# A change to a kernel

A Trainium2 kernel in raw Bass. Each change is traced through the code before it is run; then its result is given, and at the end why.

## The inputs

From the reference program:

~~~python
kernel_name = 'mk_adaln_attn_ffn_d1_seqx_r4_553b1d'
~~~

The reference program's inputs, by name, type and shape:

~~~text
x: float32 [8, 512, 256]
cond_1024: float32 [8, 256]
L0_cond_Wx: float32 [256, 256]
L0_cond_Wh: float32 [256, 256]
L0_cond_b: float32 [256]
L0_attn_A_log: float32 [64]
L0_attn_D: float32 [256]
L0_attn_C_re: float32 [256, 64]
L0_attn_C_im: float32 [256, 64]
L0_attn_log_dt: float32 [256]
L0_cond2_W_f: float32 [256, 256]
L0_cond2_b_f: float32 [256]
L0_cond2_W_i: float32 [256, 256]
L0_cond2_b_i: float32 [256]
L0_cond2_W_h: float32 [256, 256]
L0_cond2_b_h: float32 [256]
L0_ffn_router_w: float32 [256, 16]
L0_ffn_router_b: float32 [16]
L0_ffn_w_gate: float32 [16, 256, 352]
L0_ffn_w_up: float32 [16, 256, 352]
L0_ffn_w_down: float32 [16, 352, 256]
L0_ffn_sw_gate: float32 [256, 352]
L0_ffn_sw_up: float32 [256, 352]
L0_ffn_sw_down: float32 [352, 256]
~~~

## The kernel

This version passes the check below. Parts that the changes do not touch are left out, as marked.

~~~python
from contextlib import ExitStack
import concourse.bass as bass
from concourse import mybir
F32 = mybir.dt.float32
I32 = mybir.dt.int32
BF16 = mybir.dt.bfloat16
F32R = mybir.dt.float32r
ACT = mybir.ActivationFunctionType
ALU = mybir.AluOpType
AX = mybir.AxisListType
P = 128
B, S, D = 8, 512, 256
C = D // P
TB = S // P
R = B * TB
Q = 32
J = P // Q
W = D // J
FILL = 256
G = 8
NST = 64
NH = NST // Q
NG = D // J
CG = 4
NCH = NG // CG
F = 352
FT = [(0, 128), (128, 128), (256, 96)]
NE, K = 16, 2
# ... lines 29 to 41 stand in the diff
HADD = 3
EARLY = 2
def build(nc, x_tok, x_steps, h0_rec, h0_gate, wx_d, wh_d, b_rec_d, a_bc_d, a_q_d, dt_bc_d, dt_q_d, c_q_d, d_k_d,
          gate_w, gate_b, router_w, router_b, sh_gate, sh_up, sh_down, ex_gate, ex_up, ex_down,
# ... lines 46 to 52 stand in the diff
        def sem(name):
            return ctx.enter_context(nc.semaphore(name))
        xtok = sb("xtok", [P, R, D])
        brow = sb("brow", [1, D])
        h0r = sb("h0r", [P, C, B])
        h0g = sb("h0g", [P, C, B])
        a_bc = sb("a_bc", [P, NST])
        a_q = sb("a_q", [P, NH])
        dt_bc = sb("dt_bc", [P, NG, J])
        dt_q = sb("dt_q", [P, NG])
        c_q = sb("c_q", [P, NG, NH])
        d_k = sb("d_k", [P, NCH])
        dta_q = sb("dta_q", [P, NG, NH])
        lam = sb("lam", [P, NG, NH])
        gb = sb("gb", [P, 3, C])
        rw = sb("rw", [P, C, NE])
        rb = sb("rb", [P, NE])
        ident = sb("ident", [P, P])
        consts = sb("consts", [P, 8])
        iota_t = sb("iota_t", [P, P])
        tri = sb("tri", [P, 2, P])
        resets = sb("resets", [P, NE, R])
# ... lines 75 to 81 stand in the diff
        hring = sb("hring", [P, 2 * G, C, B])
        shared = ExitStack()
        wx = shared.enter_context(nc.sbuf_tensor("wx", [P, C, D], F32))
        wh = shared.enter_context(nc.sbuf_tensor("wh", [P, C, D], F32))
        gw = shared.enter_context(nc.sbuf_tensor("gw", [P, 3, C, D], F32))
        big = shared.enter_context(nc.sbuf_tensor("big", [P, R * D], F32))
        uT = big[:, :].rearrange("p (k t b) -> p k t b", k=C, b=B)
        hidT = big[:, :].rearrange("p (c r t) -> p c r t", c=C, t=P)
        tok = shared.enter_context(nc.sbuf_tensor("tok", [P, R * DX], F32))
        u_tok = tok[:, 0:R * D].rearrange("p (g j r) -> p g j r", j=J, r=R)
        hid_tok = tok[:, :].rearrange("p (r d) -> p r d", d=DX)
        mid = shared.enter_context(nc.sbuf_tensor("mid", [P, R * D], F32))
        x1T = mid[:, :].rearrange("p (c r t) -> p c r t", c=C, t=P)
        blank = mid[:, 0:CT * DX].rearrange("p (t d) -> p t d", t=CT)
# ... lines 96 to 110 left out
        ust = part(8192, [2, CG, J, R])
        stt = part(9216, [2, CG * NH, R])
        xc = part(9728, [2, CG * NH, R])
        ysb = part(10240, [2, CG, P])
        ctmp = part(11264, [CG * NH, B])
        cblk = part(11328, [CG, NH, J])
        ksb = part(11392, [P])
        gbuf = part(0, [2, 8, 512])
        rt = part(0, [14, R * NE])
        sm = part(7168, [16, R])
        idx = arena[:, 7680:7680 + 4 * R].bitcast(I32).rearrange("p (k r) -> p k r", k=4)
        wt = part(7808, [2, R])
        lgT = part(8000, [2, 512])
        sw = part(9100, [EW])
# ... lines 125 to 148 stand in the diff
        sact_lo = place("sact_lo", [P, 3, 512])
        sh_hi, sh_lo = (sh_hi0, sh_hi1), (sh_lo0, sh_lo1)
        taken.close()
        taken = ctx
        place("weights_old", [P, OLD], F32)
        eact_hi = place("eact_hi", [P, 3, CAP])
        eact_lo = place("eact_lo", [P, 3, CAP])
        ew_lo1 = place("ew_lo1", [P, EW])
        place("big_rest", [P, R * D - 6 * CAP - EW], F32)
        ew_hi = place("ew_hi", [P, 2, EW])
        ew_lo0 = place("ew_lo0", [P, EW])
        place("tok_rest", [P, R * DX - 3 * EW], F32)
        place("mid_front", [P, XG], F32)
        xgT_hi = place("xgT_hi", [P, C, CAP])
        xgT_lo = place("xgT_lo", [P, C, CAP])
        place("mid_rest", [P, R * D - XG - 2 * C * CAP], F32)
        place("arena_all", [P, 11776], F32)
        ew_lo = (ew_lo0, ew_lo1)
        gate_of = lambda w: w[:, 0:C * F].rearrange("p (c f) -> p c f", c=C)
        up_of = lambda w: w[:, C * F:2 * C * F].rearrange("p (c f) -> p c f", c=C)
        down_of = lambda w: w[:, 2 * C * F:EW].rearrange("p (f d) -> p f d", f=3)
        swg, swu, swd = gate_of(sw), up_of(sw), down_of(sw)
        ps = ctx.enter_context(nc.psum_tensor("ps", [P, 8, 512], F32))
        names = """s_first s_const s_x s_ps0 s_zero s_dtm s_dta s_lam s_kq s_kqe s_kc s_kmm s_kev s_sum s_zt s_h s_xdone s_hist
# ... lines 173 to 199 stand in the diff
            return pair, 2 + pair
        def sums_at(group, t):
            return ps[:, 2 * group + t % 2, t // 2 * W:(t // 2 + 1) * W]
        def u_out(engine, copy, half, done):
            for n in range(half, 2 * C * TB, 2):
                tb, k, bq = n // (2 * C), n // 2 % C, n % 2
                engine.wait_ge(s_utr, n + 1)
                for j in range(J):
                    last = copy(u_tok[:, Q * k:Q * k + Q, j, :].rearrange("p g (b t) -> p g b t", t=TB)[:, :, 4 * bq:4 * bq + 4, tb],
                                ps[:, 2 + n % 4, :].rearrange("p (b j g) -> p j g b", b=4, j=J)[:, j])
                last.then_inc(done, 1)
        @block.sync
        def _(sp):
            sp.dma_start(xst[:, 0], x_steps[0]).then_inc(s_xs[0], 16)
            for dst, src in first:
                sp.dma_start(dst[:], src).then_inc(s_first, 16)
# ... lines 216 to 222 stand in the diff
            def ahead(i, z):
                sp.wait_ge(s_xdone, 2 * i + z + 1)
                sp.dma_start(xst[:, z], x_steps[bass.ds(2 * i + 2 + z, 1)].rearrange("o p k t b -> (o p) k t b")).then_inc(s_xs[z], 16)
            with sp.Fori(0, NCH) as i:
                for z in range(2):
                    ahead(i, z)
# ... lines 229 to 235 stand in the diff
                sp.dma_start(xtok[:, bass.ds(i * (R // PIECES) - NCH * (R // PIECES), R // PIECES)], x_tok[:, bass.ds(i * (R // PIECES) - NCH * (R // PIECES), R // PIECES)]).then_inc(s_x, 16)
                for e in range(NE // PIECES):
                    sp.dma_start(slots_in[bass.ds(i * (NE // PIECES * CAP) + (e * CAP - NCH * NE // PIECES * CAP), CAP)].rearrange("(p t) d -> p (t d)", p=P), blank.rearrange("p t d -> p (t d)")).then_inc(s_zf, 16)
            with sp.Fori(NCH + PIECES, S // G // 2 - 1) as i:
                for z in range(2):
                    ahead(i, z)
            for dst, src in late:
                sp.dma_start(dst[:], src).then_inc(s_late, 16)
            sp.wait_ge(s_kst, 16 + 16 * CG * NCH)
            kt = bass.AP(k_pad.tensor, 1, [[1, P], [2 * P * NG, J], [2 * P, NG], [1, P]])
            def toeplitz(z, chunk):
                for g in range(CG):
                    sp.dma_start(tp[:, z, g, :, 0:P], kt[:, :, bass.ds(chunk * CG + g, 1), :].rearrange("p j o t -> p j (o t)")).then_inc(s_t0[z], 16)
            for z in range(2):
                toeplitz(z, z)
            with sp.Fori(1, NCH // 2) as i:
# ... lines 252 to 254 left out
            sp.wait_ge(s_x1, NCH)
            sp.dma_start(swg, sh_gate).then_inc(s_sw, 16)
            sp.dma_start(swu, sh_up).then_inc(s_sw, 16)
            sp.dma_start(swd, sh_down).then_inc(s_sw, 16)
            def weights(z, e):
                sp.dma_start(gate_of(ew[:, z]), ex_gate[bass.ds(e, 1)].rearrange("o p c f -> (o p) c f")).then_inc(s_ew[z], 16)
                sp.dma_start(up_of(ew[:, z]), ex_up[bass.ds(e, 1)].rearrange("o p c f -> (o p) c f")).then_inc(s_ew[z], 16)
                sp.dma_start(down_of(ew[:, z]), ex_down[bass.ds(e, 1)].rearrange("o p c f -> (o p) c f")).then_inc(s_ew[z], 16)
            def inputs(z, e):
                sp.dma_start(xg[:, z], slots_in[bass.ds(e * CAP, CAP)].rearrange("(t p) d -> p t d", p=P)).then_inc(s_xg[z], 16)
# ... lines 265 to 273 stand in the diff
                    sp.wait_ge(s_dest, 2 * i + z + 1)
                    inputs(z, 2 * i + z + 2)
                    sp.wait_ge(s_wlo, 2 * i + z + 1)
# ... lines 277 to 295 stand in the diff
            def power_args(z, chunk):
# ... lines 297 to 302 stand in the diff
            def keep(i, half):
                group = hring[:, G * half:G * half + G][:, ::-1].rearrange("p t k b -> p k t b")
                pool.wait_ge(s_zero, 1)
                pool.wait_ge(s_h, 4 * G * i + 2 * G * half + 2 * G + 2)
                pool.tensor_tensor(uT[:, :, bass.ds(i * (-2 * G) + (S - G - G * half), G), :], group, zeros, ALU.add).then_inc(s_hist, 1)
            with pool.Fori(0, NCH - 1) as i:
                keep(i, 0)
                pool.wait_ge(s_zero, 1)
# ... lines 311 to 313 left out
            for half in range(2):
                keep(NCH - 1, half)
            pool.wait_ge(s_kmm, NCH)
# ... lines 317 to 321 left out
            with pool.Fori(NCH, S // G // 2) as i:
                for half in range(2):
                    keep(i, half)
            def conv_args(s, z):
                pool.wait_ge(s_zero, 1)
                pool.wait_ge(s_tmm, s + 1)
                power_args(z, s + 2)
                pool.wait_ge(s_zero, 1)
                pool.wait_ge(s_qmm, 2 * s + 2)
                decay_args(z, s + 2, s_qa)
            with pool.Fori(0, NCH // 2 - 1) as i:
                for z in range(2):
                    conv_args(2 * i + z, z)
            def gate_products(n, b, z):
                v = lambda m: gbuf[:, z, m]
                started = not isinstance(n, int)
                pool.wait_ge(s_zero, 1)
                pool.wait_ge(s_r, n + 1)
                pool.tensor_tensor(v(4), v(0), v(2), ALU.mult).then_inc(s_ap, 1)
                if started:
                    pool.wait_ge(s_zero, 1)
                    pool.wait_ge(s_cs, n - 1)
                pool.tensor_tensor(v(5), v(1), v(2), ALU.mult).then_inc(s_ip, 1)
                pool.wait_ge(s_zero, 1)
                pool.wait_ge(s_ip, n + 1)
                pool.wait_ge(s_fic, 3 * n + 3)
                pool.tensor_tensor(v(5), v(5), v(3), ALU.mult).then_inc(s_new, 1)
# ... lines 349 to 352 left out
            def scaled_new(n, z):
                pool.wait_ge(s_zero, 1)
                pool.wait_ge(s_q, n + 1)
                pool.wait_ge(s_new, n + 1)
                pool.tensor_tensor(gbuf[:, z, 5], gbuf[:, z, 5], gbuf[:, z, 7], ALU.mult).then_inc(s_w, 1)
            def hidden_sum(n, b, z):
                pool.wait_ge(s_zero, 1)
                pool.wait_ge(s_cs, n + 1)
                pool.tensor_tensor(hidT[:, z, bass.ds(TB * b, TB), :].rearrange("p r t -> p (r t)"), gbuf[:, z, 7], gbuf[:, z, 6], ALU.add).then_inc(s_hid, 1)
# ... lines 362 to 369 left out
            def add_hidden(b):
                for c in range(C):
                    pool.wait_ge(s_hev, 2 * b + c + 1)
                    pool.tensor_tensor(xtok[:, 4 * b:4 * b + 4, c * P:(c + 1) * P], xtok[:, 4 * b:4 * b + 4, c * P:(c + 1) * P],
                                       hid_tok[:, 4 * b:4 * b + 4, c * P:(c + 1) * P], ALU.add).then_inc(s_hadd, 1)
            def early_products(b):
                for f, (f0, fw) in enumerate(FT):
# ... lines 377 to 379 left out
                    pool.tensor_tensor(sact3[0:fw, f], early_sil[0:fw, f], early_up[0:fw, f], ALU.mult).then_inc(s_sact, 1)
            early_products(0)
            add_hidden(0)
            pool.wait_ge(s_swhi, 1)
            pool.wait_ge(s_gmm, 2 * B)
            pool.tensor_tensor(sw_lo[:], sw, sw_hi[:].bitcast(F32), ALU.subtract).then_inc(s_swlo, 1)
            early_products(1)
            for b in range(1, HADD):
# ... lines 388 to 399 stand in the diff
            def weights_lo(i, z, wait):
                pool.wait_ge(s_zero, 1)
                pool.wait_ge(s_whi, 2 * i + z + 1)
                if wait:
                    pool.wait_ge(s_edn, 10 * i + 5 * z - 5)
                pool.tensor_tensor(ew_lo[z][:], ew[:, z], ew_hi[:, z].bitcast(F32), ALU.subtract).then_inc(s_wlo, 1)
            def expert(i, z, first, more):
                pool.wait_ge(s_xg[z], 16 * i + 16)
# ... lines 408 to 425 stand in the diff
        def _(pe):
            pe.wait_ge(s_ps0, 1)
            pe.wait_ge(s_zero, 1)
            zero16 = zero[:].bitcast(BF16)
            def keep_up(columns):
                nc.tensor.matmul(ps[:, 6, 0:columns], zero16[:, 0:P], zero16[:, 0:columns], start=True, stop=True)
            def kernel_sums(piece):
                half, h = piece // NH, piece % NH
# ... lines 434 to 478 left out
            IT = S // G // 2
            with pe.Fori(0, NCH) as i:
                for bank in range(2):
                    steps(i, bank, True, True)
            with pe.Fori(NCH, IT - 1) as i:
# ... lines 484 to 488 left out
            pe.wait_ge(s_late, LATE)
            n = 0
            for tb in range(TB):
                for k in range(C):
                    for bq in range(2):
                        if n >= 4:
                            pe.wait_ge((s_uev, s_uea)[n % 2], (n - 4) // 2 + 1)
                        for b in range(4):
                            last = nc.tensor.transpose(ps[:, 2 + n % 4, b * P:(b + 1) * P], uT[:, k, S - (tb + 1) * P:S - tb * P, 4 * bq + b], ident[:])
# ... lines 498 to 544 left out
            with pe.Fori(2, NCH // 2) as i:
# ... lines 546 to 549 left out
            carried(NCH - 1, 1)
            by_time(NCH - 2, 0, True)
            by_time(NCH - 1, 1, True)
            def x1_turned(b):
                for c in range(C):
# ... lines 555 to 558 left out
                    for tb in range(TB):
                        last = nc.tensor.transpose(ps[:, 6 + c, tb * P:(tb + 1) * P], xtok[:, 4 * b + tb, c * P:(c + 1) * P], ident[:])
                    last.then_inc(s_x1tr, 1)
            def hid_turned(b):
                pe.wait_ge(s_hid, 2 * b + 2)
                for c in range(C):
# ... lines 565 to 568 left out
                    for tb in range(TB):
                        last = nc.tensor.transpose(ps[:, 6 + c, tb * P:(tb + 1) * P], hidT[:, c, 4 * b + tb, :], ident[:])
                    last.then_inc(s_htr, 1)
            pe.wait_ge(s_x1, NCH)
# ... lines 573 to 601 left out
            def shared_down(b):
# ... lines 603 to 606 left out
                if b >= 1:
                    pe.wait_ge(s_sacc, b)
# ... lines 609 to 641 left out
            def inputs_turned(i, z, units):
                pe.wait_ge(s_xg[z], 16 * i + 16)
                for u in units:
                    if u == 2:
                        pe.wait_ge(s_xev, 6 * i + 3 * z + 1)
                    for c, t, bank, at in TURNS[u]:
                        last = nc.tensor.transpose(ps[:, bank, at * P:(at + 1) * P], xg[:, z, t, c * P:(c + 1) * P], ident[:])
                    last.then_inc(s_xtr, 1)
# ... lines 650 to 673 left out
            def expert(i, z, first, more):
                pe.wait_ge(s_xev, 6 * i + 3 * z + 3)
                pe.wait_ge(s_wlo, 2 * i + z + 1)
                for m in range(6):
                    hf, f = m // 3, m % 3
                    f0, fw = FT[f]
                    if not (first and m < 2):
                        pe.wait_ge(s_eact, 12 * i + 6 * z + m - 1)
# ... lines 682 to 686 left out
                    last.then_inc(s_emm, 1)
                if more:
                    inputs_turned(i + z, 1 - z, (0, 1))
                for t in range(CT):
                    pe.wait_ge(s_elo, 12 * i + 6 * z + (3 if (t + 1) * P <= HALF else 6))
                    if not (first and t < 2):
                        pe.wait_ge(s_eev, 10 * i + 5 * z + t - 1)
# ... lines 694 to 696 left out
                    last.then_inc(s_edn, 1)
# ... lines 698 to 708 left out
        def _(act):
# ... lines 710 to 713 left out
            nc.scalar.activation(dt_bc[:], dt_bc[:], ACT.Exp).then_inc(s_dtm, 1)
            nc.scalar.activation(dt_q[:], dt_q[:], ACT.Exp).then_inc(s_dtm, 1)
            act.wait_ge(s_dta, 1)
            nc.scalar.activation(lam[:], dta_q[:], ACT.Exp, scale=-float(P)).then_inc(s_lam, 1)
            def steps(i, kernel, conv=False):
                for n in range(2 * G):
# ... lines 720 to 724 left out
                    if kernel and 2 <= n < 2 + CG * NH:
                        if n == 2:
                            act.wait_ge(s_kq, i + 1)
                        last = nc.scalar.activation(qx[:, 0, n - 2], qx[:, 0, n - 2], ACT.Exp, scale=-1.0)
# ... lines 729 to 732 left out
            with act.Fori(0, NCH) as i:
                steps(i, True)
            def first_args(n):
# ... lines 736 to 739 left out
                if decay:
                    last = nc.scalar.activation(qx[:, z, NH * g:NH * g + NH], qx[:, z, NH * g:NH * g + NH], ACT.Exp, scale=-1.0)
                else:
                    last = nc.scalar.activation(tp[:, z, g, :, P:P + NST], tp[:, z, g, :, P:P + NST], ACT.Exp, scale=consts[:, 4:5])
                if g == CG - 1:
                    last.then_inc(s_qe if decay else s_pe, 1)
            with act.Fori(NCH, S // G // 2 - 1) as i:
                steps(i, False)
            steps(S // G // 2 - 1, False, True)
            u_out(act, lambda to, v: nc.scalar.activation(to, v, ACT.Copy), 1, s_uea)
            def powers(s, z):
                act.wait_ge(s_pa, s + 1)
                nc.scalar.activation(tp[:, z, :, :, P:P + NST], tp[:, z, :, :, P:P + NST], ACT.Exp, scale=consts[:, 4:5]).then_inc(s_pe, 1)
            def decays(s, z):
                act.wait_ge(s_qa, s + 1)
                nc.scalar.activation(qx[:, z], qx[:, z], ACT.Exp, scale=-1.0).then_inc(s_qe, 1)
            def sums_out(s, z, hb, wait):
# ... lines 757 to 759 left out
                nc.scalar.activation(ysb[:, z, 2 * hb:2 * hb + 2], ps[:, 2 * z + hb, 0:2 * (P + NST)].rearrange("p (g t) -> p g t", g=2)[:, :, 0:P], ACT.Copy).then_inc(s_y, 1)
# ... lines 761 to 765 left out
            with act.Fori(1, NCH // 2 - 1) as i:
# ... lines 767 to 771 left out
            for z in range(2):
                for hb in range(2):
                    sums_out(NCH - 2 + z, z, hb, True)
            act.preload_act_table(ACT.Sigmoid)
            def x1_out(b):
                for c in range(C):
                    act.wait_ge(s_zero, 1)
                    act.wait_ge(s_x1tr, 2 * b + c + 1)
                    nc.scalar.activation(x1T[:, c, bass.ds(TB * b, TB), :], ps[:, 6 + c, :].rearrange("p (r t) -> p r t", r=TB), ACT.Copy).then_inc(s_x1ev, 1)
# ... lines 781 to 786 left out
            def hid_out(b):
                for c in range(C):
                    act.wait_ge(s_zero, 1)
                    act.wait_ge(s_htr, 2 * b + c + 1)
                    nc.scalar.activation(hid_tok[:, bass.ds(TB * b, TB), c * P:(c + 1) * P], ps[:, 6 + c, :].rearrange("p (r d) -> p r d", r=TB), ACT.Copy).then_inc(s_hev, 1)
# ... lines 792 to 805 left out
            nc.scalar.activation(sw_hi[:], sw, ACT.Copy).then_inc(s_swhi, 1)
# ... lines 807 to 809 left out
            def shared_silu(nf):
# ... lines 811 to 821 left out
                nc.scalar.activation(early_up[0:fw, nf % 3], ps[0:fw, up, :], ACT.Copy).then_inc(s_ssil, 1)
# ... lines 823 to 827 left out
            nc.scalar.activation(lgT, ps[:, 4:6, :], ACT.Copy).then_inc(s_lge, 1)
# ... lines 829 to 832 left out
            def weights_hi(i, z, parts):
                if 0 in parts:
                    act.wait_ge(s_ew[z], 48 * i + 48)
                for p in parts:
                    at = (gate_of, up_of, down_of)[p]
                    last = nc.scalar.activation(at(ew_hi[:, z]), at(ew[:, z]), ACT.Copy)
                if 2 in parts:
                    last.then_inc(s_whi, 1)
            def inputs_hi(i, z, units):
                for u in units:
                    act.wait_ge(s_xtr, 6 * i + 3 * z + u + 1)
                    c, t, bank, at = TURNS[u][0]
                    n = len(TURNS[u])
                    if u < 2:
                        ins = nc.scalar.activation(xgT_hi[:, u, 0:n * P], ps[:, bank, 0:n * P], ACT.Copy)
                    else:
                        ins = nc.scalar.activation(xgT_hi[:, :, t * P:(t + 1) * P], ps[:, bank, at * P:(at + n) * P].rearrange("p (c t) -> p c t", c=C), ACT.Copy)
                    ins.then_inc(s_xhi, 1)
            def expert(i, z, first, more):
                def product_hi(m):
                    hf, f = m // 3, m % 3
                    fw = FT[f][1]
                    act.wait_ge(s_eact, 12 * i + 6 * z + m + 1)
# ... lines 856 to 864 stand in the diff
                    if not (first and m < 2):
                        act.wait_ge(s_eact, 12 * i + 6 * z + m - 1)
                    nc.scalar.activation(esil[0:fw, m % 2], ps[0:fw, m % 2, 0:HALF], ACT.Silu).then_inc(s_esil, 1)
                    if m >= 1:
                        product_hi(m - 1)
                    if more and 1 <= m <= 3:
                        weights_hi(i + z, 1 - z, (m - 1,))
                product_hi(5)
                if more:
                    inputs_hi(i + z, 1 - z, (0, 1))
                for t in range(CT):
# ... lines 876 to 878 left out
            def shared_hidden_hi(b):
                if b == EARLY + 1:
                    act.wait_ge(s_sact, 3 * EARLY)
                nc.scalar.activation(sh_hi[b % 2][:], hidT[:, :, 4 * b:4 * b + 4, :].rearrange("p c r t -> p c (r t)"), ACT.Copy).then_inc(s_shhi, 1)
            def shared_product_hi(nf):
# ... lines 884 to 888 left out
                nc.scalar.activation(sact_hi[0:fw, f], ssil[0:fw, nf % 2], ACT.Copy).then_inc(s_sahi, 1)
# ... lines 890 to 900 left out
            act.wait_ge(s_sc, 16 * R * K)
# ... lines 902 to 911 left out
        def _(dve):
# ... lines 913 to 923 left out
            nc.vector.tensor_tensor(dta_q[:], dt_q[:].unsqueeze(2).to_broadcast([P, NG, NH]), a_q[:].unsqueeze(1).to_broadcast([P, NG, NH]), ALU.mult).then_inc(s_dta, 1)
            def kernel_states(i):
                c = c_q[:, bass.ds(CG * i, CG), :].rearrange("p g h -> p (g h)")
                nc.vector.tensor_tensor(cblk.rearrange("p g h j -> p (g h) j"), c.unsqueeze(2).to_broadcast([P, CG * NH, J]), consts[:, 0:J].unsqueeze(1).to_broadcast([P, CG * NH, J]), ALU.mult).then_inc(s_kc, 1)
            def kernel_out(i):
                dve.wait_ge(s_kmm, i + 1)
                dve.wait_ge(s_kst, 16 * CG * i + 16)
                nc.vector.tensor_scalar(ksb[:, 1:P], ps[:, 4, 1:P], 1.0, None, ALU.mult)
                nc.vector.tensor_tensor(ksb[:, 0:1], ps[:, 4, 0:1], d_k[:, bass.ds(i, 1)], ALU.add).then_inc(s_kev, 1)
            IT = S // G // 2
# ... lines 934 to 945 left out
            with dve.Fori(0, NCH) as i:
                steps(i, True)
            with dve.Fori(NCH, IT) as i:
                steps(i, False)
            u_out(dve, lambda to, v: nc.vector.tensor_copy(to, v), 0, s_uev)
            def states(z, chunk):
                nc.vector.tensor_scalar(ust[:, z].rearrange("p g j r -> p (g j r)"), u_tok[:, bass.ds(CG * chunk, CG)].rearrange("p g j r -> p (g j r)"), 1.0, None, ALU.mult).then_inc(s_ust, 1)
            def carry(chunk, z):
# ... lines 954 to 958 left out
                sv = stt[:, z].rearrange("p n (b t) -> p n b t", t=TB)
                lv = lam[:, bass.ds(CG * chunk, CG), :].rearrange("p g h -> p (g h)").unsqueeze(2).to_broadcast([P, CG * NH, B])
                for tb in range(1, TB - 1):
                    link(nc.vector.tensor_tensor(ctmp, sv[:, :, :, tb - 1], lv, ALU.mult))
                    link(nc.vector.tensor_tensor(sv[:, :, :, tb], sv[:, :, :, tb], ctmp, ALU.add))
                cv = c_q[:, bass.ds(CG * chunk, CG), :].rearrange("p g h -> p (g h)").unsqueeze(2).unsqueeze(3).to_broadcast([P, CG * NH, B, TB - 1])
                nc.vector.tensor_tensor(xc[:, z].rearrange("p n (b t) -> p n b t", t=TB)[:, :, :, 1:TB], sv[:, :, :, 0:TB - 1], cv, ALU.mult).then_inc(s_xc, 1)
            def add_x(chunk, z):
                dve.wait_ge(s_ytr, chunk + 1)
                for j in range(J):
                    xv = xtok[:, :, bass.ds(NG * j + CG * chunk, CG)].rearrange("p r g -> p g r")
                    last = nc.vector.tensor_tensor(xv, ps[:, 4 + z, :].rearrange("p (g j r) -> p j g r", g=CG, j=J)[:, j], xv, ALU.add)
# ... lines 971 to 982 left out
            with dve.Fori(1, NCH // 2 - 1) as i:
# ... lines 984 to 988 left out
            chain[0] = base + PER * (NCH - 2)
            for z in range(2):
                carry(NCH - 2 + z, z)
                add_x(NCH - 4 + z, z)
            for z in range(2):
                add_x(NCH - 2 + z, z)
            zeros = zero[:]
            def sums(n, z):
                dve.wait_ge(s_w, n + 1)
                nc.vector.tensor_tensor_scan(gbuf[:, z, 7], gbuf[:, z, 5], zeros, 0.0, ALU.add, ALU.add).then_inc(s_cs, 1)
            def divide(n, z):
                v = lambda m: gbuf[:, z, m]
                dve.wait_ge(s_fic, 3 * n + 2)
                link(nc.vector.scalar_tensor_tensor(v(2), v(0), EPS, v(1), ALU.add, ALU.add))
                nc.vector.reciprocal(v(2), v(2)).then_inc(s_r, 1)
            def products(n, b, z):
                v = lambda m: gbuf[:, z, m]
                dve.wait_ge(s_ap, n + 1)
                link(nc.vector.tensor_scalar(v(4), v(4), EPS, None, ALU.add))
                nc.vector.tensor_tensor_scan(v(7)[:, ::-1], v(4)[:, ::-1], zeros, 1.0, ALU.mult, ALU.add).then_inc(s_q, 1)
                nc.vector.tensor_tensor_scan(v(6), v(4), zeros, h0g[:, z, bass.ds(b, 1)], ALU.mult, ALU.add)
# ... lines 1010 to 1024 left out
            def shared_sum(b):
# ... lines 1026 to 1030 left out
                for q in range(2):
                    last = nc.vector.tensor_tensor(xtok[:, 4 * b + 2 * q:4 * b + 2 * q + 2, :], ps[:, 4 + q, :].rearrange("p (r d) -> p r d", r=2), xtok[:, 4 * b + 2 * q:4 * b + 2 * q + 2, :], ALU.add)
                last.then_inc(s_sacc, 1)
# ... lines 1034 to 1038 left out
            wide = lambda m: sm[:, m].unsqueeze(2).to_broadcast([P, R, NE])
            each = lambda a: a.unsqueeze(1).to_broadcast([P, R, NE])
            dve.wait_ge(s_ltr, 1)
            for q in range(2):
                for tb in range(TB):
                    last = nc.vector.tensor_tensor(v(0).rearrange("p (b t) e -> p b t e", t=TB)[:, J * q:J * q + J, tb], ps[:, 2 * q, tb * P:(tb + 1) * P].rearrange("p (j e) -> p j e", j=J)[:, :, 0:NE],
                                                   rb[:].unsqueeze(1).to_broadcast([P, J, NE]), ALU.add)
# ... lines 1046 to 1049 left out
            link(nc.vector.tensor_reduce(row(1), v(1), AX.X, ALU.add))
            link(nc.vector.reciprocal(row(2), row(1)))
            link(nc.vector.tensor_tensor(v(2), v(1), wide(2), ALU.mult))
            for k in range(K):
                p, val, at, eq, oh = 2 + 4 * k, 3 + k, 5 + k, 3, 4 + k
                if k == 1:
                    link(nc.vector.scalar_tensor_tensor(v(p), v(4), -4.0, v(2), ALU.mult, ALU.add))
                link(nc.vector.tensor_reduce(row(val), v(p), AX.X, ALU.max))
                link(nc.vector.tensor_tensor(v(eq), v(p), wide(val), ALU.is_equal))
                link(nc.vector.scalar_tensor_tensor(v(eq), v(eq), -float(NE), each(iota_e[:, 0]), ALU.mult, ALU.add))
                link(nc.vector.tensor_reduce(row(at), v(eq), AX.X, ALU.min))
                link(nc.vector.tensor_tensor(v(oh), each(iota_e[:, 1]), wide(at), ALU.is_equal))
            nc.vector.tensor_tensor(v(9), v(4), v(5), ALU.add).then_inc(s_cnt, 1)
            link(nc.vector.tensor_tensor(row(11), row(3), row(4), ALU.add))
            link(nc.vector.tensor_scalar(row(11), row(11), 1e-9, None, ALU.add))
            link(nc.vector.reciprocal(row(11), row(11)))
            both = lambda m: sm[:, m:m + K]
            link(nc.vector.tensor_tensor(both(12), both(3), row(11).unsqueeze(1).to_broadcast([P, K, R]), ALU.mult))
# ... lines 1068 to 1070 left out
            by_e = lambda m: rt[:, m].rearrange("p (e r) -> p e r", r=R)
            link(nc.vector.tensor_copy(by_e(7), ps[:, 7, :].rearrange("p (r e) -> p e r", e=NE)))
            link(nc.vector.tensor_tensor_scan(rt[:, 8], resets[:].rearrange("p e r -> p (e r)"), rt[:, 7], 0.0, ALU.mult, ALU.add))
            link(nc.vector.tensor_tensor(v(3), ps[:, 6, :].rearrange("p (r e) -> p r e", e=NE), by_e(8).rearrange("p e r -> p r e"), ALU.add))
            link(nc.vector.tensor_tensor(rt[:, 10:10 + K], rt[:, 4:4 + K], rt[:, 3].unsqueeze(1).to_broadcast([P, K, R * NE]), ALU.mult))
            link(nc.vector.tensor_reduce(both(7), rt[:, 10:10 + K].rearrange("p k (r e) -> p k r e", e=NE), AX.X, ALU.add))
            nc.vector.tensor_scalar(both(9), both(7), float(CAP), None, ALU.is_lt)
            link(nc.vector.tensor_scalar(both(14), both(7), float(CAP - 1), float(NE * CAP), ALU.min, ALU.add))
            nc.vector.scalar_tensor_tensor(both(14), both(5), float(CAP), both(14), ALU.mult, ALU.add)
            link(nc.vector.tensor_scalar(both(7), both(9), -float(2 * NE * CAP), float(2 * NE * CAP), ALU.mult, ALU.add))
            nc.vector.tensor_tensor(idx[:, 0:K], both(7), both(14), ALU.add).then_inc(s_idx, 1)
            nc.vector.tensor_tensor(wt[:, 0:K], both(12), both(9), ALU.mult).then_inc(s_wt, 1)
# ... lines 1083 to 1086 left out
            for b in range(1, B):
                if b >= EARLY:
                    for f, (f0, fw) in enumerate(FT):
                        nf = 3 * b + f
                        dve.wait_ge(s_ssil, nf + 1)
                        nc.vector.tensor_tensor(ssil[0:fw, nf % 2], ssil[0:fw, nf % 2], ps[0:fw, shared_banks(nf)[1], :], ALU.mult).then_inc(s_sact, 1)
# ... lines 1093 to 1099 left out
                if b >= 1 and HADD <= b + 2 < B:
                    rows = slice(TB * (b + 2), TB * (b + 3))
                    nc.vector.tensor_tensor(xtok[:, rows], xtok[:, rows], hid_tok[:, rows, 0:D], ALU.add).then_inc(s_hadd2, 1)
            def inputs_lo(i, z):
                for u, tiles in enumerate(TURNS):
                    dve.wait_ge(s_xhi, 6 * i + 3 * z + u + 1)
# ... lines 1106 to 1112 left out
                    ins.then_inc(s_xev, 1)
            def expert(i, z, first, more):
                def product_lo(m):
                    hf, f = m // 3, m % 3
                    fw = FT[f][1]
                    dve.wait_ge(s_ehi, 12 * i + 6 * z + m + 1)
                    at = slice(hf * HALF, (hf + 1) * HALF)
                    nc.vector.tensor_tensor(eact_lo[0:fw, f, at], eprod[0:fw, m % 2], eact_hi[0:fw, f, at].bitcast(F32), ALU.subtract).then_inc(s_elo, 1)
                for m in range(6):
                    fw = FT[m % 3][1]
                    dve.wait_ge(s_esil, 12 * i + 6 * z + m + 1)
                    if not (first and m < 2):
                        dve.wait_ge(s_elo, 12 * i + 6 * z + m - 1)
                    nc.vector.tensor_tensor(eprod[0:fw, m % 2], esil[0:fw, m % 2], ps[0:fw, 2 + m % 2, 0:HALF], ALU.mult).then_inc(s_eact, 1)
                    if m >= 1:
                        product_lo(m - 1)
                product_lo(5)
                if more:
                    inputs_lo(i + z, 1 - z)
            inputs_lo(0, 0)
            shared_sum(B - 1)
            for z in range(2):
                expert(0, z, z == 0, True)
            with dve.Fori(1, NE // 2 - 1) as i:
                for z in range(2):
# ... lines 1138 to 1151 stand in the diff
           L0_ffn_sw_up, L0_ffn_sw_down):
    import numpy as np
    import concourse.bacc as bacc
    from concourse.bass_utils import run_bass_kernel_spmd
    f32 = np.float32
    def rows(w):
        return np.asarray(w).reshape(C, P, -1).transpose(1, 0, 2)
    def rec(w):
        return np.asarray(w).reshape(J, C, Q, -1).transpose(0, 2, 1, 3).reshape(P, C, -1)
    def down(w):
        w = np.asarray(w)
        w = np.concatenate([w, np.zeros((3 * P - F, D), f32)])
        return w.reshape(3, P, D).transpose(1, 0, 2)
    x = np.asarray(x)
    cond = np.asarray(cond_1024)
    a_log, c_re, dt = np.asarray(L0_attn_A_log), np.asarray(L0_attn_C_re), np.asarray(L0_attn_log_dt)
    d_k = np.zeros((J, Q, NCH), f32)
    d_k[:, :J] = np.asarray(L0_attn_D).reshape(J, NCH, CG).transpose(2, 0, 1)
    consts = np.zeros((P, 8), f32)
    consts[np.arange(P), np.arange(P) // Q] = 1
    consts[:, 4] = -(np.arange(P) + 1)
    resets = np.ones((P, NE, R), f32)
    resets[:, :, 0] = 0
    iota_e = np.stack([np.arange(NE), np.arange(NE) - NE]).astype(f32)
    tri = np.stack([np.triu(np.ones((P, P)), 1) - 1, np.ones((P, P))], 1).astype(f32)
    arrays = {
        "x_tok": x.reshape(B, TB, P, D).transpose(2, 0, 1, 3).reshape(P, R, D),
        "x_steps": x.reshape(B, S // G, G, C, P).transpose(1, 4, 3, 2, 0),
# ... lines 1180 to 1183 left out
        "b_rec": np.asarray(L0_cond_b)[None],
        "a_bc": np.broadcast_to(a_log, (P, NST)),
        "a_q": np.tile(a_log.reshape(NH, Q).T, (J, 1)),
        "dt_bc": np.broadcast_to(dt.reshape(J, NG).T, (P, NG, J)),
        "dt_q": np.repeat(dt.reshape(J, NG), Q, 0),
        "c_q": c_re.reshape(J, NG, NH, Q).transpose(0, 3, 1, 2).reshape(P, NG, NH),
        "d_k": d_k.reshape(P, NCH),
        "gate_w": np.stack([rows(np.asarray(w).T) for w in (L0_cond2_W_f, L0_cond2_W_i, L0_cond2_W_h)], 1),
        "gate_b": np.stack([np.asarray(v).reshape(C, P).T for v in (L0_cond2_b_f, L0_cond2_b_i, L0_cond2_b_h)], 1),
        "router_w": rows(L0_ffn_router_w),
        "router_b": np.broadcast_to(np.asarray(L0_ffn_router_b), (P, NE)),
        "sh_gate": rows(L0_ffn_sw_gate),
        "sh_up": rows(L0_ffn_sw_up),
        "sh_down": down(L0_ffn_sw_down),
        "ex_gate": np.stack([rows(w) for w in np.asarray(L0_ffn_w_gate)]),
        "ex_up": np.stack([rows(w) for w in np.asarray(L0_ffn_w_up)]),
        "ex_down": np.stack([down(w) for w in np.asarray(L0_ffn_w_down)]),
        "ident": np.eye(P, dtype=f32),
        "consts": consts,
        "iota_t": np.broadcast_to(np.arange(P, dtype=f32), (P, P)),
# ... lines 1204 to 1215 stand in the diff
~~~

## The check

Each version is built for the chip and then run in the instruction-level simulator with its race detector on. The run must end, and the outputs must be finite and agree with the reference within bounds. A version can fail by a data race, a semaphore race, a deadlock, NaN or inf, wrong values, a read of memory that it has not written, or a refusal by the build. The simulator fills memory that was never written with NaN and refuses most reads of bytes that still belong to an earlier tile.

## Change 1, to the kernel above

~~~diff
--- before.py
+++ after.py
@@ -29,13 +29,11 @@
 CAP = int(-(-1.25 * B * S * K // NE))
 CT = CAP // P
 HALF = CAP // 2
-DX = D + 1
+DX = D + 2
 XG = 2 * CT * DX
 EW = 2 * C * F + 3 * D
 N = B * S
-NOWHERE = 2 * K * N
 PIECES = 8
-BACK = 4
 EPS = 1e-8
 WARM = 8
 TURNS = [[(0, t, 6, t) for t in range(4)], [(1, t, 7, t) for t in range(4)], [(c, 4, 6, c) for c in range(2)]]
@@ -46,7 +44,6 @@
           ident_d, consts_d, iota_t_d, tri_d, resets_d, iota_e_d, rows_to_d, out):
     k_pad = nc.dram_tensor("k_pad", [D, 2 * P], F32).ap()
     slots_in = nc.dram_tensor("slots_in", [NE * CAP, DX], F32).ap()
-    results = nc.dram_tensor("results", [K * N, D], F32).ap()
     with ExitStack() as ctx:
         def sb(name, shape, dt=F32):
             return ctx.enter_context(nc.sbuf_tensor(name, shape, dt))
@@ -75,7 +72,8 @@
         iota_e = sb("iota_e", [P, 2, NE])
         zero = sb("zero", [P, 512])
         sw_hi = sb("sw_hi", [P, EW], F32R)
-        rows_to = sb("rows_to", [P, K, R])
+        rows_to = sb("rows_to", [P, R + CT])
+        share = sb("share", [P, 2, CT])
         dest = sb("dest", [P, 2, CT], I32)
         xst = sb("xst", [P, 2, C, G, B])
         zt = sb("zt", [P, 2, W])
@@ -125,24 +123,24 @@
         sact3 = mid[:, 6416:7952].rearrange("p (f t) -> p f t", f=3)
         ssil = part(8000, [2, 512])
         early_sil = mid[:, 0:1536].rearrange("p (z t) -> p z t", z=3)
-        early_up = mid[:, 2576:4112].rearrange("p (z t) -> p z t", z=3)
+        early_up = mid[:, 2584:4120].rearrange("p (z t) -> p z t", z=3)
         xg = mid[:, 0:XG].rearrange("p (z t d) -> p z t d", z=2, t=CT)
-        esil = mid[:, 5136:5776].rearrange("p (z t) -> p z t", z=2)
-        eprod = mid[:, 5776:6416].rearrange("p (z t) -> p z t", z=2)
+        esil = mid[:, 5140:5780].rearrange("p (z t) -> p z t", z=2)
+        eprod = mid[:, 5780:6420].rearrange("p (z t) -> p z t", z=2)
         yo = arena[:, 0:2560].rearrange("p (z t d) -> p z t d", z=2, t=CT)
         ew = arena[:, 2560:2560 + 2 * EW].rearrange("p (z w) -> p z w", z=2)
-        back = (big[:, :].rearrange("p (r d) -> p r d", d=D), tok[:, 0:R * D].rearrange("p (r d) -> p r d", d=D))
+        home = out[0:N, :].rearrange("(p r) d -> p r d", r=R)
         shared.close()
         taken = ExitStack()
         def place(name, shape, dt=F32R):
             return taken.enter_context(nc.sbuf_tensor(name, shape, dt))
         OLD = 5 * C * D
         sw_lo = place("sw_lo", [P, EW])
-        place("weights_rest", [P, OLD - EW + R * D + R * DX + 2576], F32)
+        place("weights_rest", [P, OLD - EW + R * D + R * DX + 2584], F32)
         sh_hi1 = place("sh_hi1", [P, C, 512])
         sh_lo1 = place("sh_lo1", [P, C, 512])
         sh_hi0 = place("sh_hi0", [P, C, 512])
-        place("mid_gap", [P, 6416 - 2576 - 3 * C * 512], F32)
+        place("mid_gap", [P, 6416 - 2584 - 3 * C * 512], F32)
         sact_hi = place("sact_hi", [P, 3, 512])
         place("mid_end", [P, R * D - 6416 - 3 * 512], F32)
         sh_lo0 = place("sh_lo0", [P, C, 512])
@@ -173,27 +171,26 @@
             s_utr s_uev s_uea s_ust s_pa s_pe s_qa s_qe s_tmm s_st s_xc s_qmm s_y s_ytr s_x1 s_c s_out
             s_x1tr s_x1ev s_gmm s_fic s_r s_ap s_ip s_new s_q s_w s_cs s_hid s_htr s_hev s_hadd s_hadd2 s_lg s_lge s_ltr s_z s_e s_cnt s_rank s_idx s_wt
             s_sw s_swhi s_swlo s_shhi s_shlo s_sahi s_salo s_smm s_ssil s_sact s_sdn s_sacc s_sc s_zf
-            s_yz s_rows s_dest s_xtr s_xhi s_xev s_whi s_wlo s_emm s_esil s_eact s_ehi s_elo s_edn s_eev s_comb""".split()
+            s_blank s_rows s_dest s_xtr s_xhi s_xev s_whi s_wlo s_emm s_esil s_eact s_ehi s_elo s_edn s_eev""".split()
         sems = {n: sem(n) for n in names}
         (s_first, s_const, s_x, s_ps0, s_zero, s_dtm, s_dta, s_lam, s_kq, s_kqe, s_kc, s_kmm, s_kev, s_sum, s_zt, s_h, s_xdone, s_hist,
          s_utr, s_uev, s_uea, s_ust, s_pa, s_pe, s_qa, s_qe, s_tmm, s_st, s_xc, s_qmm, s_y, s_ytr, s_x1, s_c, s_out,
          s_x1tr, s_x1ev, s_gmm, s_fic, s_r, s_ap, s_ip, s_new, s_q, s_w, s_cs, s_hid, s_htr, s_hev, s_hadd, s_hadd2, s_lg, s_lge, s_ltr, s_z, s_e, s_cnt, s_rank, s_idx, s_wt,
          s_sw, s_swhi, s_swlo, s_shhi, s_shlo, s_sahi, s_salo, s_smm, s_ssil, s_sact, s_sdn, s_sacc, s_sc, s_zf,
-         s_yz, s_rows, s_dest, s_xtr, s_xhi, s_xev, s_whi, s_wlo, s_emm, s_esil, s_eact, s_ehi, s_elo, s_edn, s_eev, s_comb) = [sems[n] for n in names]
+         s_blank, s_rows, s_dest, s_xtr, s_xhi, s_xev, s_whi, s_wlo, s_emm, s_esil, s_eact, s_ehi, s_elo, s_edn, s_eev) = [sems[n] for n in names]
         s_xs = [sem("s_xs0"), sem("s_xs1")]
         s_kst = sem("s_kst")
         s_late = sem("s_late")
         s_t0 = [sem("s_t00"), sem("s_t01")]
         s_yst = [sem("s_yst0"), sem("s_yst1")]
-        s_back = [sem(f"s_back{g}") for g in range(R // BACK)]
         s_ew = [sem("s_ew0"), sem("s_ew1")]
         s_xg = [sem("s_xg0"), sem("s_xg1")]
         block = ctx.enter_context(nc.Block())
         first = ((wx, wx_d), (tri, tri_d), (brow, b_rec_d), (wh, wh_d), (h0r, h0_rec))
         loads = ((a_q, a_q_d), (dt_q, dt_q_d), (a_bc, a_bc_d),
-                 (dt_bc, dt_bc_d), (c_q, c_q_d), (d_k, d_k_d), (consts, consts_d), (iota_t, iota_t_d))
+                 (dt_bc, dt_bc_d), (c_q, c_q_d), (d_k, d_k_d), (consts, consts_d), (iota_t, iota_t_d), (rows_to, rows_to_d))
         late = ((ident, ident_d), (h0g, h0_gate), (gw, gate_w), (gb, gate_b), (rw, router_w), (rb, router_b),
-                (resets, resets_d), (iota_e, iota_e_d), (rows_to, rows_to_d))
+                (resets, resets_d), (iota_e, iota_e_d))
         FIRST_LOADED, LOADED, LATE = 16 * len(first), 16 * len(loads), 16 * len(late)
         def shared_banks(nf):
             pair = nf if nf < 2 else (nf + 1) % 2
@@ -216,7 +213,7 @@
             sp.dma_start(xst[:, 1], x_steps[1]).then_inc(s_xs[1], 16)
             for dst, src in loads:
                 sp.dma_start(dst[:], src).then_inc(s_const, 16)
-            sp.wait_ge(s_zero, 2)
+            sp.wait_ge(s_zero, 1)
             sp.dma_start(k_pad[:, 0:P].rearrange("(c p) t -> p c t", p=P), zero[:, 0:C * P].rearrange("p (c t) -> p c t", c=C)).then_inc(s_kst, 16)
             sp.wait_ge(s_kst, 16)
             kv = k_pad[:, P:2 * P].rearrange("(c q j) t -> j c q t", c=J, j=CG)
@@ -229,7 +226,7 @@
                 sp.wait_ge(s_kev, i + 1)
                 for j in range(CG):
                     sp.dma_start(kv[j, :, bass.ds(i, 1)].rearrange("c q t -> (c q) t"), ksb[Q * j:Q * j + J]).then_inc(s_kst, 16)
-                sp.dma_start(results[bass.ds(i * (K * N // NCH), K * N // NCH)].rearrange("(p t d) c -> p t (d c)", p=P, d=2), zero[:].unsqueeze(1).to_broadcast([P, K * N // NCH // P // 2, 2 * D])).then_inc(s_yz, 16)
+            sp.wait_ge(s_blank, 1)
             with sp.Fori(NCH, NCH + PIECES) as i:
                 for z in range(2):
                     ahead(i, z)
@@ -265,9 +262,16 @@
             sp.wait_ge(s_idx, 1)
             for z in range(2):
                 weights(z, z)
+            def first_sum(b):
+                sp.wait_ge(s_sacc, b + 1)
+                sp.dma_start(home[:, TB * b:TB * b + TB], xtok[:, TB * b:TB * b + TB]).then_inc(s_out, 16)
+            for b in range(B - 2):
+                first_sum(b)
             sp.wait_ge(s_sc, 16 * R * K)
             for z in range(2):
                 inputs(z, z)
+            for b in range(B - 2, B):
+                first_sum(b)
             with sp.Fori(0, NE // 2 - 1) as i:
                 for z in range(2):
                     sp.wait_ge(s_xtr, 6 * i + 3 * z + 3)
@@ -277,19 +281,11 @@
                     weights(z, 2 * i + z + 2)
             for z in range(2):
                 sp.wait_ge(s_yst[z], 8 * CT * NE)
-            sp.wait_ge(s_edn, CT * NE)
-            for g in range(R // BACK):
-                for k in range(K):
-                    sp.dma_start(back[k][:, BACK * g:BACK * g + BACK], results[k * N + g * BACK * P:k * N + (g + 1) * BACK * P].rearrange("(r p) d -> p r d", p=P)).then_inc(s_back[g], 16)
-            for g in range(R // BACK):
-                sp.wait_ge(s_comb, K * BACK * (g + 1))
-                sp.dma_start(out[:, BACK * g:BACK * g + BACK], xtok[:, BACK * g:BACK * g + BACK]).then_inc(s_out, 16)
-            sp.wait_ge(s_out, 16 * (R // BACK))
+            sp.wait_ge(s_out, 16 * B)
         @block.gpsimd
         def _(pool):
             pool.memset(zero[:], 0.0).then_inc(s_zero, 1)
-            pool.memset(blank[:, :, 0:D], 0.0)
-            pool.memset(blank[:, :, D:DX], float(NOWHERE)).then_inc(s_zero, 1)
+            pool.memset(blank, 0.0).then_inc(s_rows, 1)
             def decay_args(z, chunk, done):
                 d = dta_q[:, bass.ds(CG * chunk, CG), :].rearrange("p g h -> p (g h)")
                 pool.tensor_tensor(qx[:, z], d.unsqueeze(2).to_broadcast([P, CG * NH, P]), iota_t[:].unsqueeze(1).to_broadcast([P, CG * NH, P]), ALU.mult).then_inc(done, 1)
@@ -297,6 +293,8 @@
                 pool.tensor_tensor(tp[:, z, :, :, P:P + NST].rearrange("p g j n -> p (g j) n"), dt_bc[:, bass.ds(CG * chunk, CG), :].rearrange("p g j -> p (g j)").unsqueeze(2).to_broadcast([P, CG * J, NST]),
                                    a_bc[:].unsqueeze(1).to_broadcast([P, CG * J, NST]), ALU.mult).then_inc(s_pa, 1)
             pool.wait_ge(s_const, LOADED)
+            pool.wait_ge(s_rows, 1)
+            pool.tensor_copy(blank[:, :, D], rows_to[:, R:R + CT]).then_inc(s_blank, 1)
             pool.wait_ge(s_dta, 1)
             decay_args(0, 0, s_kq)
             zeros = zero[:, 0:C * G * B].rearrange("p (k t b) -> p k t b", k=C, b=B)
@@ -388,12 +386,13 @@
                 add_hidden(b)
             pool.wait_ge(s_zf, 16 * NE)
             pool.wait_ge(s_idx, 1)
-            pool.wait_ge(s_late, LATE)
+            pool.wait_ge(s_wt, 1)
+            pool.tensor_copy(hid_tok[:, :, D], rows_to[:, 0:R])
             for k in range(K):
                 if k >= 1:
                     pool.wait_ge(s_sc, 16 * R * k)
-                pool.tensor_copy(hid_tok[:, :, D], rows_to[:, k]).then_inc(s_rows, 1)
-                pool.wait_ge(s_rows, k + 1)
+                pool.tensor_copy(hid_tok[:, :, D + 1], wt[:, k]).then_inc(s_rows, 1)
+                pool.wait_ge(s_rows, k + 2)
                 for r in range(R):
                     pool.indirect_dma_start(out=slots_in[:, :], out_offset=bass.IndirectOffsetOnAxis(ap=idx[:, k, r:r + 1], axis=0),
                                             in_=hid_tok[:, r, :], in_offset=None, bounds_check=NE * CAP - 1, oob_is_err=False).then_inc(s_sc, 16)
@@ -408,18 +407,21 @@
                 if not first:
                     pool.wait_ge(s_yst[z], 16 * CT * i)
                 pool.wait_ge(s_zero, 1)
+                pool.tensor_copy(share[:, z], xg[:, z, :, D + 1])
                 pool.tensor_copy(dest[:, z], xg[:, z, :, D]).then_inc(s_dest, 1)
                 if more:
                     weights_lo(i + z, 1 - z, not (first and z == 0))
                 pool.wait_ge(s_dest, 2 * i + z + 1)
+                if i + z > 0:
+                    pool.wait_ge(s_yst[1 - z], 16 * CT * (i + z))
                 for t in range(CT):
                     pool.wait_ge(s_eev, 10 * i + 5 * z + t + 1)
                     pool.wait_ge(s_zero, 1)
-                    pool.indirect_dma_start(out=results[:, :], out_offset=bass.IndirectOffsetOnAxis(ap=dest[:, z, t:t + 1], axis=0),
-                                            in_=yo[:, z, t], in_offset=None, bounds_check=K * N - 1, oob_is_err=False).then_inc(s_yst[z], 16)
-            pool.wait_ge(s_yz, 16 * NCH)
+                    pool.indirect_dma_start(out=out[:, :], out_offset=bass.IndirectOffsetOnAxis(ap=dest[:, z, t:t + 1], axis=0),
+                                            in_=yo[:, z, t], in_offset=None, bounds_check=N + CAP - 1, oob_is_err=True, compute_op=ALU.add).then_inc(s_yst[z], 16)
             weights_lo(0, 0, False)
             pool.wait_ge(s_smm, 3 * B)
+            pool.wait_ge(s_out, 16 * B)
             for e in range(NE):
                 expert(e // 2, e % 2, e < 2, e + 1 < NE)
         @block.tensor
@@ -856,9 +858,11 @@
                     nc.scalar.activation(eact_hi[0:fw, f, hf * HALF:(hf + 1) * HALF], eprod[0:fw, m % 2], ACT.Copy).then_inc(s_ehi, 1)
                 def results_out(t):
                     act.wait_ge(s_edn, 10 * i + 5 * z + t + 1)
+                    if t == 0:
+                        act.wait_ge(s_dest, 2 * i + z + 1)
                     if t == 0 and not isinstance(i, int) or t == 0 and i > 0:
                         act.wait_ge(s_yst[z], 16 * CT * i)
-                    nc.scalar.activation(yo[:, z, t], ps[:, 4 + (z + t) % 2, 0:D], ACT.Copy).then_inc(s_eev, 1)
+                    nc.scalar.activation(yo[:, z, t], ps[:, 4 + (z + t) % 2, 0:D], ACT.Copy, scale=share[:, z, t:t + 1]).then_inc(s_eev, 1)
                 for m in range(6):
                     fw = FT[m % 3][1]
                     act.wait_ge(s_emm, 12 * i + 6 * z + m + 1)
@@ -1138,14 +1142,6 @@
                     expert(i, z, False, True)
             for z in range(2):
                 expert(NE // 2 - 1, z, False, z == 0)
-            dve.wait_ge(s_wt, 1)
-            for g in range(R // BACK):
-                dve.wait_ge(s_back[g], 16 * K)
-                for k in range(K):
-                    for r in range(BACK * g, BACK * g + BACK):
-                        if k >= 1:
-                            dve.wait_ge(s_comb, K * BACK * g + (k - 1) * BACK + r % BACK + 1)
-                        nc.vector.scalar_tensor_tensor(xtok[:, r], back[k][:, r], wt[:, k, r:r + 1], xtok[:, r], ALU.mult, ALU.add).then_inc(s_comb, 1)
 def kernel(x, cond_1024, L0_cond_Wx, L0_cond_Wh, L0_cond_b, L0_attn_A_log, L0_attn_D, L0_attn_C_re, L0_attn_C_im,
            L0_attn_log_dt, L0_cond2_W_f, L0_cond2_b_f, L0_cond2_W_i, L0_cond2_b_i, L0_cond2_W_h, L0_cond2_b_h,
            L0_ffn_router_w, L0_ffn_router_b, L0_ffn_w_gate, L0_ffn_w_up, L0_ffn_w_down, L0_ffn_sw_gate,
@@ -1204,12 +1200,12 @@
         "tri": tri,
         "resets": resets,
         "iota_e": np.broadcast_to(iota_e, (P, 2, NE)),
-        "rows_to": np.arange(K * N, dtype=f32).reshape(K, R, P).transpose(2, 0, 1),
+        "rows_to": np.concatenate([np.arange(N, dtype=f32).reshape(P, R), N + np.arange(CAP, dtype=f32).reshape(P, CT)], 1),
     }
     arrays = {"in_" + n: np.ascontiguousarray(a) for n, a in arrays.items()}
     nc = bacc.Bacc("TRN2", target_bir_lowering=False, num_devices=1)
     args = [nc.dram_tensor(n, a.shape, mybir.dt.from_np(a.dtype), kind="ExternalInput").ap() for n, a in arrays.items()]
-    out = nc.dram_tensor("out", [P, R, D], F32, kind="ExternalOutput").ap()
+    out = nc.dram_tensor("out", [N + CAP, D], F32, kind="ExternalOutput").ap()
     build(nc, *args, out)
     got = run_bass_kernel_spmd(nc, [arrays], core_ids=[0]).results[0]["out"]
-    return got.reshape(P, B, TB, D).transpose(1, 2, 0, 3).reshape(B, S, D)
+    return got[0:N].reshape(P, B, TB, D).transpose(1, 2, 0, 3).reshape(B, S, D)
~~~

### Trace

1. The diff, in order.
- Constants: `DX` 257→258, so `XG = 2*5*258` = 2580. `NOWHERE`, `BACK` and the DRAM tensor `results` go.
- SBUF: `rows_to` becomes [P, 37]; `share` [P, 2, 5] is new.
- Views of `mid`: `early_up` 2584:4120, `esil` 5140:5780, `eprod` 5780:6420. Placeholder sizes become 2584. `home` views `out[0:N]`; `back` goes.
- Semaphores: `s_yz`, `s_comb`, `s_back` go; `s_blank` comes. `rows_to` moves from `late` to `loads`.
- SP: `s_zero` wait 2→1, zeroing of `results` removed, wait on `s_blank`, `first_sum` added, final gather removed.
- Pool: one memset of `blank` with an inc on `s_rows`, copy of column D, `s_wt` wait, columns D and D+1 of `hid_tok`, `share` copy, `s_yst[1 - z]` wait, accumulating scatter into `out`, wait on `s_out`.
- ACT: `s_dest` wait, `scale=share[...]`. DVE: combine loop removed.
- Host: new `rows_to`; `out` is [N + CAP, D].

2. Numbers. CAP = ceil(1.25*8*512*2/16) = 640, CT = 5, HALF = 320, R = 32, N = 4096, EW = 2176. SBUF change: `tok` +32*4 = +128 B, `rows_to` 37 against 64 floats = -108 B, `share` +40 B. Growth is 60 B, too small for a sum to be useful.

3. Is `blank` complete before its DMA? Pool memsets it (`s_rows` = 1), waits `LOADED` = 144, which now includes `rows_to`, then `pool.wait_ge(s_rows, 1)`, copies column D and increments `s_blank`. SP waits `s_blank` 1 before the PIECES loop. Only one `s_zero` increment remains, and the SP wait is now 1.

4. `s_rows` in the scatter: 1 from the memset, 2 after k=0, 3 after k=1; the waits are k+2 = 2 and 3. The column D copy is not counted itself. Pool's core k handles the same 16 partitions of each instruction in turn, and the counted copy follows it on the same partitions. `wt` sits at arena 7808, beyond `ew` (ends 6912), and `s_wt` is now waited by Pool.

5. Row mapping. `home` row = p*32 + r, and `np.arange(N).reshape(P, R)` gives the same. Padding rows are N + p*5 + t; `slots_in` filled by `"(p t) d -> p (t d)"` puts them at distinct slots. Within one expert real tokens are distinct and padding rows are distinct, so no index repeats in a DMA. The highest index is N + 639, equal to `bounds_check`.

6. Can accumulates of two experts overlap? e=0 has no earlier one. e=1 (i=0, z=1) waits `s_yst[0]` ≥ 80, all five of e=0. e=2 waits `s_yst[1]` ≥ 80, all of e=1. e=15 (i=7, z=1) waits `s_yst[0]` ≥ 640, all eight even experts. The Trainium skill's DMA page warns that accumulating DMAs on the same bytes need the earlier semaphore; these waits provide it.

7. `first_sum` against the accumulates: Pool waits `s_out` ≥ 16*8 = 128 before the first expert, so rows 0..4095 are in place. Hang question: sums 6 and 7 follow `inputs(z, z)` on SP, and `shared_sum(B - 1)` follows `inputs_lo(0, 0)` on DVE, which needs those inputs. SP issues the inputs first. PE's order around lines 609 to 641 is left out; nothing printed closes a cycle.

8. `share`: Pool copies it, then `dest`, which increments `s_dest`; ACT waits `s_dest` 2i+z+1 at t == 0. For e+2 the rewrite waits `s_yst[z]` ≥ 80*i, which follows every ACT read through `s_eev`. SP reloads `xg[z]` only after `s_dest`. A per-partition scale is a legal ACTIVATE operand.

9. `mid` layout. `xgT_hi` starts at XG = 2580 and `xgT_lo` ends at 5140 if placement is dense; `esil` starts at 5140. The old view began at 5136 where dense placement ended at 5130. Were tensors padded to 32 B, `mid_front` would take 2584 floats and `xgT_lo` would end at 5144, overlapping `esil[:, 0, 0:4]`. ACT's m=2 write there has no printed order with PE's m=3 read of the second half (PE waits only `s_eact` 2). That would be a race, but the allocator's rounding is not printed, so it stays a risk.

10. `eprod` now ends at 6420, over the first four columns of `sact_hi` and `sact3` at 6416. DVE runs `shared_sum(B - 1)` before `expert(0, ...)`, and that sum consumes PE's last shared product, which read `sact_hi`. Its wait line is left out.

11. Who writes `out[N:N + CAP]` before the accumulates? The only plain write of `out` is `first_sum`, through `home = out[0:N, :]`. No other printed line writes those rows, and unchanged hidden lines were written for a [P, R, D] `out` that had no such rows.

12. Are those rows hit? Slots number 16*640 = 10240 and assignments at most 8192, so at least 2048 slots keep their padding row. Their column D+1 is zero, so `yo` = 0. The scatter with `compute_op=ALU.add` reads the destination and adds. The DMA page states that the accumulate reads its destination. Never-written memory is filled with NaN, so NaN + 0 = NaN is stored. The old code had no such read: its padding index was out of bounds with `oob_is_err=False`.

13. Does the host slice hide this? `got[0:N]` drops the rows, so the returned values could still be right. Yet the NaN arises inside an external output and in a DMA's read on every schedule, beginning with the first expert holding a padding slot.

14. Weighing. Order, indices and counts of the new scatter close at the `s_out` and `s_yst[1 - z]` waits. The certain fault is accumulation onto rows N to N+639 that nothing initialised, giving NaN; the 32 B padding overlap is only possible. The forecast is NaN on the way, with some chance that the discarded rows go unnoticed and the version passes.

Verdict before the run: it produces NaN or inf (chance of passing: 40 in 100).

### Result

The version failed with a data race.

~~~text
RaceCondition: Single-core race (core 0)
WRITE(mid) without proper synchronization with prior op READ(xgT_lo) which is PE instruction #12773, but this WRITE is only synchronized with PE instructions through #12768.
Prior Instruction I-4229 :  PE Matmult out=[dt.float32@ps_set+512:[[4096, 128], [1, 320]]] in=[dt.float32r@xgT_lo_set+960:[[1280, 128], [1, 320]], dt.float32r@ew_hi_set+352:[[4352, 128], [1, 128]]] start_tensor_calc=False stop_tensor_calc=False tile_size=(128, 128) tile_position=(0, 0) 
Current Instruction I-5943 : ACT Activation wait:S[s_eact]>=1 out=[dt.float32@mid_set+5140:[[8192, 96], [1, 320]]] in=[dt.float32@ps_set:[[4096, 96], [1, 320]], 0, 1, 0] func=ActivationFunctionType.Silu  update:S[s_esil]++1
~~~

## Trying a fix

Step 9 has it: with `mid_front` rounded to 2584, `xgT_lo` fills 3864 to 5143. ACT's write at `mid_set+5140` meets the tail of PE's read of 320 from `xgT_lo_set+960`. Both views must move up four columns, so that `esil` starts at 5144.

~~~diff
--- before.py
+++ after.py
@@ -126,6 +126,6 @@
         early_up = mid[:, 2584:4120].rearrange("p (z t) -> p z t", z=3)
         xg = mid[:, 0:XG].rearrange("p (z t d) -> p z t d", z=2, t=CT)
-        esil = mid[:, 5140:5780].rearrange("p (z t) -> p z t", z=2)
-        eprod = mid[:, 5780:6420].rearrange("p (z t) -> p z t", z=2)
+        esil = mid[:, 5144:5784].rearrange("p (z t) -> p z t", z=2)
+        eprod = mid[:, 5784:6424].rearrange("p (z t) -> p z t", z=2)
         yo = arena[:, 0:2560].rearrange("p (z t d) -> p z t d", z=2, t=CT)
         ew = arena[:, 2560:2560 + 2 * EW].rearrange("p (z w) -> p z w", z=2)
~~~

`esil` now begins where `xgT_lo` ends, and no size or count changes. `eprod` covers eight columns of `sact_hi` instead of four; DVE writes it only after `shared_sum(B - 1)`, whose left-out wait likely covers PE's last read. The larger risk is a second fault: padding rows `out[N:N + CAP]` are accumulated onto without a first write, which may surface as NaN. Chance of passing: 62 in 100.

The patched version passed the check.

The pass confirms the new offsets, on the simulator and not on a chip. The patch cures the overlap, with no wait added. It gives up four more columns of `sact_hi` to `eprod`; the left-out wait in `shared_sum` likely orders this, as the forecast said. The feared NaN did not fail the check. `mid_front` still relies on silent rounding of `XG` beside the hand-written 2584, a place worth making explicit.

## Why change 1 failed

The deciding rule is that each placed tensor starts at a multiple of 32 B. The offsets before the change fit it: 2570 rounded to 2576, and 2576 + 2560 = 5136 was where `esil` began, so those lines did not overlap.

A chip would be harmed. ACT's m=0 write to `esil` overwrites the four shared columns before PE's m=3 reads them, since that read waits for `s_eact` 2. Slots 636 to 639 then use false low parts, which matters where they hold tokens (not run).

The trace in hindsight. Step 9 found the overlap and the unordered m=2 and m=3 pair, then left it as a risk because "the allocator's rounding is not printed". The offsets before the change showed it: `early_up` began at 2576 and `esil` at 5136. The change itself moved `early_up` to 2584, the rounded 2580, but moved `esil` by only 4. Step 9 noted 5136 against 5130 and did not draw the conclusion. It also missed that the m=0 write damages the operand in order, apart from any race. Step 14 was wrong to call the overlap only possible.

Step 2 left out the same rounding. `rows_to` goes from 256 B to 160 B and `share` takes 64 B, so with the 128 B of `tok` the growth is 96 B and not 60 B. This does no harm.

Steps 12 to 14 took NaN in rows N to N+639 of `out` for certain, assuming that the NaN fill of unwritten memory reaches an external output, and step 14 forecast the failure from it. The patched version leaves those accumulates as they are and passed, so they do not fail the check. Whether those rows held NaN in the simulator is not printed, and `got[0:N]` drops them.

To carry over. When a resized buffer is both placed by an allocator and mirrored by hand-written offsets, recover the rounding from the old constants (here 2570 to 2576, hence 5136) and recompute each mirrored offset, here the view that starts where the last placed tensor ends.
